# A change to a kernel

A Trainium2 kernel in raw Bass for eight cores. Each change is traced through the code before it is run; then its result is given, and at the end why.

## The inputs

From the reference program:

~~~python
kernel_name = 'mk_xattn_seq_d2_seqx_r8_d480f5'
~~~

The reference program's inputs, by name, type and shape, before any split over the cores:

~~~text
x: float32 [8, 256, 128]
ctx_1024: float32 [8, 256, 128]
fside_1x16xSxS2_0: float32 [1, 16, 256, 256]
mask_BxSxS2_bk1: bool [8, 256, 256]
mask_BxSxS2_bk0: bool [8, 256, 256]
L0_xattn_attn_2d_bias: float32 [1, 16, 256, 256]
L0_xattn_sa_wq: float32 [128, 128]
L0_xattn_sa_bq: float32 [128]
L0_xattn_sa_wk: float32 [128, 128]
L0_xattn_sa_bk: float32 [128]
L0_xattn_sa_wv: float32 [128, 128]
L0_xattn_sa_bv: float32 [128]
L0_xattn_sa_wo: float32 [128, 128]
L0_xattn_sa_bo: float32 [128]
L0_xattn_sa_g: float32 [128]
L0_xattn_sa_b: float32 [128]
L0_xattn_ca_wq: float32 [128, 128]
L0_xattn_ca_bq: float32 [128]
L0_xattn_ca_wk: float32 [128, 128]
L0_xattn_ca_bk: float32 [128]
L0_xattn_ca_wv: float32 [128, 128]
L0_xattn_ca_bv: float32 [128]
L0_xattn_ca_wo: float32 [128, 128]
L0_xattn_ca_bo: float32 [128]
L0_xattn_ca_g: float32 [128]
L0_xattn_ca_b: float32 [128]
L0_xattn_ff_w1: float32 [128, 512]
L0_xattn_ff_b1: float32 [512]
L0_xattn_ff_w2: float32 [512, 128]
L0_xattn_ff_b2: float32 [128]
L0_xattn_ff_g: float32 [128]
L0_xattn_ff_b: float32 [128]
L1_xattn_qn_w: float32 [128]
L1_xattn_qn_b: float32 [128]
L1_xattn_cn_w: float32 [128]
L1_xattn_cn_b: float32 [128]
L1_xattn_n2_w: float32 [128]
L1_xattn_n2_b: float32 [128]
L1_xattn_q_w: float32 [128, 128]
L1_xattn_kv_w: float32 [128, 256]
L1_xattn_proj_w: float32 [128, 128]
L1_xattn_proj_b: float32 [128]
L1_xattn_fc1_w: float32 [128, 512]
L1_xattn_fc1_b: float32 [512]
L1_xattn_fc2_w: float32 [512, 128]
L1_xattn_fc2_b: float32 [128]
~~~

## The kernel

This version passes the check below. Parts that the changes do not touch are left out, as marked.

~~~python
import concourse.bass as bass
from concourse import mybir
from contextlib import ExitStack
B, S, D, H, F = 8, 256, 128, 16, 512
P = 128
HD = D // H
KT = S // P
EPS = 1e-5
MASKED = -2.0 ** 100
SCALE = {"A": float(D) ** -0.5, "C": float(D) ** -0.5, "L": float(HD) ** -0.5}
CORES = 8
HALVES = S // P
NB = B * HALVES // CORES
JOBS = [("A", 0), ("C", 0), ("A", 1), ("C", 1), ("L", 0), ("L", 1)]
HG = 4
NG = H // HG
PAIR = 2
UNITS = H // PAIR
HALF_UNITS = UNITS // 2
N_UNITS = UNITS * len(JOBS)
QK = P + S
ALL, QUERIES, KEYS = slice(0, QK), slice(0, P), slice(P, QK)
PARTS = 4
Q_HI, Q_LO, K_HI, K_LO = slice(0, 2), slice(2, 4), slice(0, 4, 2), slice(1, 4, 2)
PACKS = {
# ... lines 26 to 34 left out
UNDER = {"start1": ("last", 0), "start2": ("last", 2 * P)}
NC = F // P
COLUMN = {"Aq": 0, "Ak": 1, "Cq": 2, "Ck": 3, "b1": 4, "fc1_b": 8, "Av": 12, "Cv": 13, "gK": 14, "bK": 15,
          "gQ": 16, "bQ": 17, "gN": 18, "bN": 19, "lo_rows": 20, "q_lo": 21, "k_lo": 22,
          "first_q": 23, "first_k": 27}
VECTORS = ["Ao_b", "gA", "bA", "Co_b", "gC", "bC", "ff_b2", "gF", "bF", "Lo_b", "fc2_b"]
S_BANKS, T_BANKS, STAGE_BANKS = 3, 2, 2
LEAD_S, LEAD_M = 3, 3
N_SHIFTED = 5
N_PROBS = 2
HEADS_BUFFERS = 2
WARM_UPS = 5
PLACES = {
    "tensor": {
        -3: [("first0", "A", 0), ("first1", "A", 0), ("first2", "A", 0)], -1: [("first3", "A", 0)],
        0.25: [("qk", "C", 0), ("v", "A", 0)], 1.25: [("v", "C", 0)], 1.5: [("qk", "A", 1)], 4.25: [("qk", "C", 1)],
        5.5: [("v", "C", 1)], 6.5: [("v", "A", 1)], 11: [("kT", "K", 0), ("fin", "A", 0)], 11.25: [("k", "L", 0)],
        12: [("oT", "A", 0)], 13.5: [("oproj", "A", 0)], 17.25: [("v", "L", 0)], 18.5: [("fin", "C", 0)],
        19.25: [("kT", "K", 1)], 20: [("oT", "C", 0), ("v", "L", 1), ("oproj", "C", 0)], 20.25: [("k", "L", 1)],
        22.25: [("ffT", "F", 0)], 23: [("ff1_1", "F", 0), ("ff1_0", "F", 0)], 24.25: [("ff2", "F", 0)],
        28.5: [("qT", "Q", 0)], 29: [("fin", "A", 1), ("q", "L", 0), ("oT", "A", 1), ("oproj", "A", 1)],
        33.25: [("fin", "C", 1)], 34.5: [("oT", "C", 1)], 35.25: [("oproj", "C", 1)], 37.25: [("ffT", "F", 1)],
        38.25: [("ff1_0", "F", 1), ("ff1_1", "F", 1)], 38.5: [("ff2", "F", 1)],
        40: [("fin", "L", 0), ("oT", "L", 0), ("qT", "Q", 1), ("q", "L", 1)], 42: [("oproj", "L", 0)],
        45.5: [("nT", "N", 0)], 47.5: [("fc1_1", "N", 0)],
        49: [("fc1_0", "N", 0), ("fin", "L", 1), ("oT", "L", 1), ("oproj", "L", 1), ("fc2", "N", 0), ("nT", "N", 1),
             ("fc1_0", "N", 1), ("fc1_1", "N", 1), ("fc2", "N", 1)],
    },
    "scalar": {
        0: [("parts0", "A", 0), ("parts1", "A", 0), ("parts2", "A", 0), ("parts3", "A", 0), ("qk", "C", 0),
            ("v", "A", 0)], 1: [("qk", "A", 1)], 3.5: [("v", "C", 0)], 4.25: [("qk", "C", 1)], 7.25: [("v", "C", 1)],
        8.5: [("widen", "A", 1), ("v", "A", 1)], 10: [("kT", "K", 0)], 11: [("oT", "A", 0)], 12.25: [("k", "L", 0)],
        18.25: [("v", "L", 0), ("widen", "L", 0)], 19.25: [("kT", "K", 1), ("oT", "C", 0), ("v", "L", 1)],
        21: [("k", "L", 1)], 22: [("ffT", "F", 0), ("ff1_0", "F", 0)], 27.5: [("qT", "Q", 0)], 28.5: [("q", "L", 0)],
        29.25: [("oT", "A", 1)], 30: [("widen", "L", 1)], 35: [("oT", "C", 1)], 36: [("ffT", "F", 1)],
        36.5: [("ff1_0", "F", 1)], 40: [("oT", "L", 0), ("qT", "Q", 1), ("q", "L", 1)], 45.5: [("nT", "N", 0)],
        49: [("oT", "L", 1), ("gelu_0", "N", 0), ("gelu_1", "N", 0), ("nT", "N", 1), ("gelu_0", "N", 1),
             ("gelu_1", "N", 1)],
    },
    "vector": {
        -3: [("first0", "A", 0), ("first1", "A", 0), ("parts0", "A", 0), ("parts1", "A", 0)],
        -2: [("first2", "A", 0), ("first3", "A", 0)], 0: [("parts2", "A", 0)],
        1: [("parts3", "A", 0), ("qk", "C", 0)], 4: [("qk", "A", 1), ("stats", "K", 0)], 6: [("qk", "C", 1)],
        8: [("norm", "K", 0)], 10: [("fin", "A", 0)], 12: [("k", "L", 0)], 13: [("oproj", "A", 0)],
        17: [("stats", "K", 1)], 18: [("norm", "K", 1)], 19: [("fin", "C", 0)],
        20: [("norm", "A", 0), ("oproj", "C", 0), ("norm", "C", 0)], 22: [("k", "L", 1), ("ff1_1", "F", 0)],
        25: [("ff2", "F", 0)], 26: [("norm", "F", 0), ("stats", "Q", 0), ("norm", "Q", 0)],
        29: [("fin", "A", 1), ("q", "L", 0), ("oproj", "A", 1)], 31: [("norm", "A", 1)], 34: [("fin", "C", 1)],
        36: [("oproj", "C", 1)], 38: [("norm", "C", 1), ("ff1_1", "F", 1), ("ff2", "F", 1), ("norm", "F", 1)],
        40: [("stats", "Q", 1), ("fin", "L", 0), ("norm", "Q", 1), ("q", "L", 1)], 43: [("oproj", "L", 0)],
        44: [("norm", "N", 0)], 48: [("fin", "L", 1)],
        49: [("oproj", "L", 1), ("norm", "N", 1), ("fc2", "N", 0), ("fc2", "N", 1)],
    },
    "gpsimd": {
        3: [("stats", "K", 0)], 11: [("resA", "A", 0)], 16: [("stats", "K", 1), ("resA", "A", 1)],
        18: [("oproj", "A", 0)], 19: [("norm", "A", 0), ("oproj", "C", 0)], 25: [("ff2", "F", 0)],
        26: [("stats", "Q", 0)], 28: [("oproj", "A", 1), ("norm", "F", 0)], 32: [("norm", "A", 1)],
        34: [("oproj", "C", 1)], 40: [("ff2", "F", 1), ("stats", "Q", 1)], 42: [("norm", "F", 1)],
        43: [("oproj", "L", 0)], 46: [("oproj", "L", 1)],
    },
}
KEEP_WARM = {("first2", "A", 0): 6, ("oproj", "C", 1): 1, ("q", "L", 1): 2, ("fc2", "N", 0): 3, ("oT", "L", 0): 5,
             ("v", "C", 1): 2, ("oproj", "L", 1): 4, ("k", "L", 0): 3, ("v", "A", 0): 3, ("oT", "L", 1): 4,
             ("fc1_0", "N", 0): 1}
TRANSFERS = [
    ("pack", "start"), ("pack", "start1"), ("pack", "start2"), ("pack", "values"), ("bias", "A", 2),
    ("pack", "cross"), ("row", "mask_A0"), ("bias", "A", 0), ("bias", "A", 1), ("pack", "second"), ("bias", "C", 0),
    ("bias", "A", 3), ("stack", "qk", "C", 0), ("bias", "C", 1), ("row", "mask_L0"), ("row", "c0"), ("bias", "C", 2),
    ("stack", "qk", "A", 1), ("row", "vectors"), ("row", "mask_A1"), ("pack", "late"), ("row", "x0"),
    ("stack", "qk", "C", 1), ("bias", "C", 3), ("row", "x1"), ("row", "c1"), ("stack", "k", "L", 0),
    ("stack", "k", "L", 1), ("row", "mask_L1"), ("pack", "last"),
]
SHIFTED_BY_SCALAR = [2, 3, 5, 11, 12, 16, 18, 19, 20, 23, 28, 31, 33, 35, 37, 39, 40, 43, 44, 46]
LEAD_A = 2
START = UNITS * JOBS.index(("L", 1))
AT_ONCE = (2 * JOBS.index(("C", 1)) + 1, 2 * JOBS.index(("L", 0)) + 1, 2 * JOBS.index(("L", 1)) + 1)
FIRST_STEP, LAST_STEP = -LEAD_S, N_UNITS + 1
IN_SCORE_BANKS = [("fc1_0", "N", 0), ("fc1_1", "N", 0)]
def agenda(engine, step):
    return PLACES[engine].get(step, [])
def number_stage_banks():
    places = PLACES["tensor"]
    uses = [use for step in sorted(places) for use in places[step] if use not in IN_SCORE_BANKS]
    return {use: (n % STAGE_BANKS, n // STAGE_BANKS) for n, use in enumerate(uses)} \
        | {use: (STAGE_BANKS + n, 0) for n, use in enumerate(IN_SCORE_BANKS)}
USES = number_stage_banks()
def unit_of(u):
    return u // UNITS, u % UNITS // HALF_UNITS, u % HALF_UNITS
def group_of(u, n):
    i, m, at = unit_of(u)
    if i == 0:
        return PAIR * m + n, at
    return PAIR * m + at // 2, at % 2 * 2 + n
def head(u, n):
    g, j = group_of(u, n)
    return g * HG + j
def unit_with(job, g, j):
    return (j, g % PAIR) if job == 0 else (g % PAIR * 2 + j // 2, j % 2)
KEY_BUFFER = {"C0": 0, "A1": 1, "C1": 0, "L0": 1, "L1": 0}
PARTS_BEFORE = {"L0": "C0", "L1": "A1"}
KEYS_BEFORE = {"C1": "C0", "L0": "A1", "L1": "C1"}
def ahead(step, lead):
    units = range(step, step + lead + 1) if step == START else [step + lead]
    return [u for u in units if 0 <= u < N_UNITS and not step < START <= u]
def two_layers(nc: bass.Bass, t_packs, t_x, t_c, t_mask_a, t_mask_l, t_bias_a, t_bias_c, t_vectors, t_out):
    f32, f32r, bf16, u8 = mybir.dt.float32, mybir.dt.float32r, mybir.dt.bfloat16, mybir.dt.uint8
    ALU, ACT = mybir.AluOpType, mybir.ActivationFunctionType
    with ExitStack() as ctx:
        def sb(name, shape, dt=f32):
            return ctx.enter_context(nc.sbuf_tensor(name, shape, dt))
        def bank(name):
            return ctx.enter_context(nc.psum_tensor(name, [P, 512], f32))
        def sem(name):
            return ctx.enter_context(nc.semaphore(name))
        jobs = [f"{layer}{b}" for layer, b in JOBS]
        batches = range(NB)
        packs = {n: sb(f"pack_{n}", [P, sum(w for _, w in parts)]) for n, parts in PACKS.items() if n not in UNDER}
        packed = {}
        for n, parts in PACKS.items():
            at = 0
# ... lines 155 to 164 left out
        mask = {f"{k}{b}": sb(f"mask_{k}{b}", [P, S], bf16) for k in "AL" for b in batches}
        bias = {"A": sb("bias_a", [P, UNITS, PAIR, S]), "C": sb("bias_c", [P, UNITS, PAIR, S])}
        vectors = sb("vectors", [P, len(VECTORS), D])
        identity16 = sb("identity16", [P, P], bf16)
        ones = sb("ones", [1, P])
        zeros = sb("zeros", [P, 512], bf16)
        warm_up, minus_half = sb("warm_up", [P, 1]), sb("minus_half", [P, KT])
        q_plain = {j: sb(f"q_plain_{j}", [P, P]) for j in jobs[1:] if j[0] in "AC"}
        qk_parts = {j: sb(f"qk_parts_{j}", [P, PARTS, QK], f32r) for j in jobs[1:] if j[0] in "AC"}
        for job, before in PARTS_BEFORE.items():
            qk_parts[job] = qk_parts[before]
# ... lines 176 to 178 left out
        first_stack = sb("first_stack", [P, NG, QK], f32r)
        queries = {j: sb(f"queries_{j}", [P, NG, P], f32r) for j in jobs[1:] if j[0] in "AC"}
        for job, before in PARTS_BEFORE.items():
            queries[job] = queries[before]
# ... lines 183 to 185 left out
        shifted = sb("shifted", [P, N_SHIFTED, PAIR, S])
        probsT = sb("probsT", [P, N_PROBS, HALF_UNITS, PAIR, KT, P])
        headsT_bufs = [sb(f"headsT_{n}", [P, NG, P]) for n in range(HEADS_BUFFERS)]
        headsT = {j: headsT_bufs[n % HEADS_BUFFERS] for n, j in enumerate(jobs)}
# ... lines 190 to 194 left out
        tiles = {"A": 1, "C": 1, "F": 1, "Q": 1, "K": KT, "N": 1}
# ... lines 196 to 205 left out
        def vec(name):
            return vectors[:, VECTORS.index(name), :]
        def column(name, n=0):
            return packed["columns"][:, COLUMN[name] + n:COLUMN[name] + n + 1]
# ... lines 210 to 221 left out
        stage_filled = [sem(f"stage_filled{n}") for n in range(len(stage_bank))]
        stage_read = [sem(f"stage_read{n}") for n in range(len(stage_bank))]
        first_hi_ready = sem("first_hi_ready")
        first_stacks = sem("first_stacks")
        hi_ready = {j: sem(f"hi_ready_{j}") for j in jobs}
        stacks_in = {j: [sem(f"stacks_in_{j}{g}") for g in range(NG)] for j in jobs}
        vector_steps = sem("vector_steps")
        variance_ready = {n: sem(f"variance_ready_{n}") for n in norms}
        rstd_ready = {n: sem(f"rstd_ready_{n}") for n in norms}
        centred_ready = {n: sem(f"centred_ready_{n}") for n in norms if n[0] in "ACF"}
        normed_ready = {n: sem(f"normed_ready_{n}") for n in norms}
        residual_ready = {j: sem(f"residual_ready_{j}") for j in jobs}
        base_ready = [sem(f"base_ready{b}") for b in batches]
        mask_ready = {n: sem(f"mask_ready_{n}") for n in mask}
        const_steps = sem("const_steps")
        query_bias = sem("query_bias")
        pads_ready = sem("pads_ready")
        keys_zeroed = sem("keys_zeroed")
        load = {n: sem(f"load_{n}") for n in [*PACKS, "vectors"]}
        load |= {f"{n}{b}": sem(f"load_{n}{b}") for n in ("x", "c", "mask_A", "mask_L") for b in batches}
        bias_in = {k: [sem(f"bias_in_{k}{n}") for n in range(NG)] for k in "AC"}
        stored = sem("stored")
        def stage_taken(eng, use):
            at, before = USES[use]
            eng.wait_ge(stage_read[at], before + 1)
        def stage_full(eng, use):
            at, before = USES[use]
            eng.wait_ge(stage_filled[at], before + 1)
            return stage_bank[at], stage_read[at]
        def stage_free(eng, use):
            at, before = USES[use]
            if before:
                eng.wait_ge(stage_read[at], before)
            return stage_bank[at], stage_filled[at]
        def source_of(layer, b):
            return {"A": (xT[b], xT[b]), "C": (xT[b], cT[b])}[layer] if layer != "L" \
                else (normedT[f"Q{b}"][:], normedT[f"K{b}"][:])
        def hidden_tiles(stage):
            first = int(stage[-1]) * NC // 2
            return range(first, first + NC // 2)
        def weighed_at(u):
            half, at = divmod(u - HALF_UNITS, HALF_UNITS)
            if half < 0 or half >= 2 * len(JOBS):
                return None
            if half in AT_ONCE:
                return (half, range(PAIR * KT)) if at == 0 else None
            return (half, (2 * at, 2 * at + 1)) if at < 2 else None
        def bias_of(layer, h):
            g, j = divmod(h, HG)
            return bias["A"][:, g // PAIR * HALF_UNITS + j, g % PAIR, :] if layer == "A" else bias["C"][:, h // PAIR, h % PAIR, :]
        def all_stacks(layer):
            return 16 * HG if layer == "L" else 16 * (HG + 1)
        def shifted_heads(u):
            by_scalar = sum(v <= u for v in SHIFTED_BY_SCALAR)
            return PAIR * (u + 1) - by_scalar, by_scalar
        def run(step):
            for u in range(FIRST_STEP, LAST_STEP + 1):
                step(u)
        block = ctx.enter_context(nc.Block())
        @block.sync
        def _(sp):
            def get(to, source, name):
                sp.dma_start(to, source).then_inc(load[name], 16)
            def pack(name):
                if name in ("late", "last"):
                    sp.wait_ge(first_stacks, NG)
                get(packs[name][:, :], t_packs[name], name)
            def load_rows(name):
                to, source = {
                    "x": (lambda b: (x_tok[b][:], t_x[b])),
                    "c": (lambda b: (c_tok[b][:], t_c[b].rearrange("(t p) d -> p t d", p=P))),
                    "mask_A": (lambda b: (mask8[f"A{b}"][:], t_mask_a[b])),
                    "mask_L": (lambda b: (mask8[f"L{b}"][:], t_mask_l[b])),
                    "vector": (lambda b: (vectors[:], t_vectors.rearrange("(a n) d -> a n d", a=1)
                                          .broadcast_to([P, len(VECTORS), D]))),
                }[name[:-1]](0 if name == "vectors" else int(name[-1]))
                get(to, source, name)
            def stack(*use):
                stage_taken(sp, use)
                job = f"{use[1]}{use[2]}"
                if job in KEYS_BEFORE:
                    sp.wait_ge(scores_ready, UNITS * (jobs.index(KEYS_BEFORE[job]) + 1))
                else:
                    sp.wait_ge(keys_zeroed, 3)
                keys, parts = keys_apart[KEY_BUFFER[job]], qk_parts[job]
                for g in range(NG):
                    if use[1] != "L":
                        rows = slice(g * HG * HD, (g + 1) * HG * HD)
                        sp.dma_start(queries[job][:, g, :].bitcast(f32), parts[rows, :, QUERIES].bitcast(f32))\
                            .then_inc(stacks_in[job][g], 16)
                    for j in range(HG):
                        rows = slice((g * HG + j) * HD, (g * HG + j + 1) * HD)
                        sp.dma_start(keys[32 * j:32 * j + 32, g, j, :].bitcast(f32), parts[rows, :, KEYS].bitcast(f32))\
                            .then_inc(stacks_in[job][g], 16)
            def load_bias(k, n):
                source = {"A": t_bias_a, "C": t_bias_c}[k]
                units = slice(2 * n, 2 * n + 2)
                sp.dma_start(bias[k][:, units, :, :], source[:, units, :, :]).then_inc(bias_in[k][n], 16)
            moves = {"pack": pack, "bias": load_bias, "stack": stack, "row": load_rows}
            for what, *of in TRANSFERS:
                moves[what](*of)
# ... lines 323 to 327 left out
        def _(pe):
            def scores(u):
                i, m, j = unit_of(u)
                (layer, b), job = JOBS[i], jobs[i]
                out = score_bank[u % S_BANKS]
                if layer == "L" and m == j == 0:
                    stage_taken(pe, ("q", layer, b))
                if i == 0 and j == 0:
                    pe.wait_ge(first_stacks, PAIR * (m + 1))
                elif i and j % 2 == 0:
                    pe.wait_ge(stacks_in[job][PAIR * m + j // 2], all_stacks(layer))
                if u >= S_BANKS:
                    pe.wait_ge(maxima_ready, PAIR * (u - S_BANKS + 1))
                if layer == "A":
                    if m == j == 0:
                        pe.wait_ge(const_steps, 4)
# ... lines 344 to 346 left out
                if i:
                    g, first = group_of(u, 0)
                    pe.matmul(out[:].rearrange("p (n s) -> p n s", n=PAIR), queries[job][:, g, :],
                              keys_apart[KEY_BUFFER[job]][:, g, first:first + PAIR, :],
                              start=layer != "A", stop=True, skip_group_check=True).then_inc(scores_ready, 1)
                    return
                rows = slice(32 * j, 32 * j + 32)
# ... lines 354 to 372 left out
            def weigh_values(half, parts):
                i, m = divmod(half, 2)
                job = jobs[i]
                if 0 in parts:
                    pe.wait_ge(exps_ready, HALF_UNITS * (half + 1))
                    if half >= 2:
                        pe.wait_ge(heads_copied, half - 1)
# ... lines 380 to 393 left out
            def project(out, use):
                stage, layer, b = use
                q_in, k_in = source_of(layer, b)
                if stage in ("qk", "k"):
                    last = pe.matmul(out[:, KEYS], packed[layer + "k"], k_in, start=True, stop=True)
                if stage == "qk":
                    last = pe.matmul(out[:, QUERIES], packed[layer + "q"], q_in[:, 0:P], start=True, stop=True)
                if stage == "q":
                    for g in range(NG):
                        last = pe.matmul(out[:, g * P:(g + 1) * P], packed["Lq"][:, g * P:(g + 1) * P], q_in,
                                         start=True, stop=True)
                if stage == "v":
                    for kt in range(KT):
                        last = pe.matmul(out[:, kt * D:(kt + 1) * D], k_in[:, kt * P:(kt + 1) * P],
                                         packed[layer + "v"], start=True, stop=True)
                return last
            def project_first(out, g):
                for cols, which in ((QUERIES, "q"), (KEYS, "k")):
                    last = pe.matmul(out[:, cols], packed[f"{which}{g}"], xT[0][:, 0:cols.stop - cols.start],
                                     start=True, stop=True)
                return last
            def transposes(out, sources):
                for n, source in enumerate(sources):
                    last = pe.transpose(out[:, n * P:(n + 1) * P], source, identity)
                return last
            def dense(use):
# ... lines 420 to 426 left out
                if stage == "ff2":
                    pe.wait_ge(load["vectors"], 16)
                    pe.matmul(out[:, 0:D], ones[:], vectors[0:1, VECTORS.index("ff_b2"), :], start=True, stop=False)
                if stage.startswith("first"):
                    pe.wait_ge(load["start"], 16)
                    if stage != "first0":
                        pe.wait_ge(load["start1" if stage == "first1" else "start2"], 16)
                elif stage in ("qk", "v") and k in "AC":
                    pe.wait_ge(load["start" if b == 0 else "second"], 16)
                    if k == "C":
                        pe.wait_ge(load["cross"], 16)
# ... lines 438 to 444 left out
                elif stage in ("kT", "qT", "nT", "ffT"):
                    norm = f"C{b}" if stage == "ffT" else name
                    pe.wait_ge(normed_ready[norm], 1)
                else:
                    before = {"q": [("qT", "Q", b)], "oT": [("fin", k, b)], "oproj": [("oT", k, b)],
                              "ff1_0": [("ffT", k, b)], "ff1_1": [("ffT", k, b)], "fc1_0": [("nT", k, b)],
                              "fc1_1": [("nT", k, b)], "ff2": [], "fc2": []}
                    for use_before in before[stage]:
                        stage_taken(pe, use_before)
                    pe.wait_ge(load["last" if k in "LN" else "late"], 16)
                if stage in ("qk", "q", "k", "v"):
                    last = project(out, use)
                elif stage.startswith("first"):
# ... lines 458 to 460 left out
                elif stage == "oT":
                    last = transposes(out, [attended[name][:].rearrange("p h c -> p (h c)")])
                elif stage == "oproj":
                    last = pe.matmul(out[:, 0:D], attendedT[name][:], packed[k + "o"], start=True, stop=True)
                elif stage in ("ffT", "qT", "kT", "nT"):
                    last = transposes(out, [normed[norm][:, t, :] for t in range(tiles[norm[0]])])
                elif stage in ("ff2", "fc2"):
                    w, fed_by = (packed["w2"], "ff1") if stage == "ff2" else (packed["fc2"], "fc1")
                    for c in range(NC):
                        if c % (NC // 2) == 0:
                            stage_taken(pe, (f"{fed_by}_{2 * c // NC}", k, b))
                        last = pe.matmul(out[:, 0:D], hiddenT[b][:, c, :], w[:, c * D:(c + 1) * D],
                                         start=stage == "fc2" and c == 0, stop=c == NC - 1)
                else:
                    w, source = (packed["w1"], normedT[f"C{b}"]) if k == "F" else (packed["fc1"], normedT[name])
                    for n, c in enumerate(hidden_tiles(stage)):
                        last = pe.matmul(out[:, n * P:(n + 1) * P], w[:, c * P:(c + 1) * P], source[:],
                                         start=True, stop=True)
                last.then_inc(filled, 1)
            def step(u):
                if u == START:
                    weigh_values(*weighed_at(u))
                for use in agenda("tensor", u):
                    dense(use)
                for v in ahead(u, LEAD_S):
                    scores(v)
                for use in agenda("tensor", u + 0.25):
                    dense(use)
                if 0 <= u < N_UNITS:
                    turn(u)
                for use in agenda("tensor", u + 0.5):
                    dense(use)
                if weighed_at(u) and u != START:
                    weigh_values(*weighed_at(u))
            pe.wait_ge(const_steps, 1)
            for _ in range(WARM_UPS):
                pe.matmul(turn_bank[0][:], zeros[:, 0:P], zeros[:], start=True, stop=True)
            run(step)
        @block.vector
        def _(dve):
            steps = [0]
            def noted(instruction):
                instruction.then_inc(vector_steps, 1)
                steps[0] += 1
            def settled():
                dve.wait_ge(vector_steps, steps[0])
            def maximum(u):
                i, m, j = unit_of(u)
                (layer, b), job = JOBS[i], jobs[i]
                if layer in "AC" and b == 0 and j % 2 == 0:
                    dve.wait_ge(bias_in[layer][u % UNITS // 2], 16)
                if layer == "L" and m == j == 0:
                    dve.wait_ge(mask_ready[job], 1)
                if u >= N_SHIFTED:
                    dve.wait_ge(turned, u - N_SHIFTED + 1)
                dve.wait_ge(scores_ready, u + 1)
                for n in range(PAIR):
                    h = head(u, n)
                    dve.tensor_tensor_reduce(
                        out=shifted[:, u % N_SHIFTED, n, :], in0=score_bank[u % S_BANKS][:, n * S:(n + 1) * S],
                        in1=mask[job][:] if layer == "L" else bias_of(layer, h),
                        scale=-1.0, scalar=3.0e38, op0=ALU.add, op1=ALU.min,
                        accum_out=neg_max[job][:, h:h + 1]).then_inc(maxima_ready, 1)
            def rows_of(name):
                k, b = name[0], int(name[1:])
                if k == "K":
                    return lambda t: c_tok[b][:, t, :]
                return lambda t: normed[f"F{b}"][:, 0, :] if k == "Q" else summed[name][:]
            def statistics(name):
                for t in range(tiles[name[0]]):
                    noted(dve.bn_stats(out=stats[name][:, t, :], in_=rows_of(name)(t)))
                settled()
                for t in range(tiles[name[0]]):
                    noted(dve.bn_aggr(out=mean_var[name][:, t, :], in_=stats[name][:, t, :]))
                settled()
                dve.tensor_scalar(mean_var[name][:, :, 1], mean_var[name][:, :, 1], EPS, None, ALU.add)\
                    .then_inc(variance_ready[name], 1)
                if name[0] in "ACF":
                    dve.scalar_tensor_tensor(out=centred[name][:], in0=rows_of(name)(0), scalar=mean_var[name][:, 0, 0:1],
                                             in1=vec("g" + name[0]), op0=ALU.subtract, op1=ALU.mult)\
                        .then_inc(centred_ready[name], 1)
            def normalise(name):
                k = name[0]
                dve.wait_ge(rstd_ready[name], 1)
                if k in "ACF":
                    dve.wait_ge(centred_ready[name], 1)
                    last = dve.scalar_tensor_tensor(out=normed[name][:, 0, :], in0=centred[name][:], scalar=rstd[name][:],
                                                    in1=vec("b" + k), op0=ALU.mult, op1=ALU.add)
                else:
                    for t in range(tiles[k]):
                        last = dve.tensor_scalar(normed[name][:, t, :], rows_of(name)(t), mean_var[name][:, t, 0:1],
                                                 rstd[name][:, t:t + 1], ALU.subtract, ALU.mult)
                last.then_inc(normed_ready[name], 1)
            def dense(use):
                stage, k, b = use
                name = f"{k}{b}"
                if stage in ("qk", "k"):
                    at, _ = USES[use]
                    source, read = stage_bank[at], stage_read[at]
                    parts = qk_parts[name]
                    if stage == "qk":
                        dve.wait_ge(hi_ready[name], 1)
                        dve.tensor_tensor(parts[:, Q_LO, QUERIES],
                                          q_plain[name][:].unsqueeze(1).broadcast_to([P, 2, P]),
                                          parts[:, Q_HI, QUERIES].bitcast(f32), op=ALU.subtract)
                    dve.wait_ge(hi_ready[name], 2 if stage == "qk" else 1)
                    keys = source[:, KEYS].unsqueeze(1).broadcast_to([P, 2, S])
                    to, hi = parts[:, K_LO, KEYS], parts[:, K_HI, KEYS].bitcast(f32)
                    if k == "L":
                        last = dve.tensor_tensor(to, keys, hi, op=ALU.subtract)
                    else:
                        last = dve.scalar_tensor_tensor(out=to, in0=keys, scalar=column(k + "k"), in1=hi, op0=ALU.add,
                                                        op1=ALU.subtract)
# ... lines 574 to 590 left out
                elif stage == "q":
                    at, _ = USES[use]
                    dve.wait_ge(hi_ready[name], 2)
                    dve.wait_ge(scores_ready, UNITS * (jobs.index(PARTS_BEFORE[name]) + 1))
                    dve.scalar_tensor_tensor(out=queries[name][:],
                                             in0=stage_bank[at][:].rearrange("p (g q) -> p g q", g=NG),
# ... lines 597 to 612 left out
                elif stage == "oproj":
                    source, read = stage_full(dve, use)
                    dve.wait_ge(residual_ready[name], 1)
                    norm = f"N{b}" if k == "L" else name
                    total = dve.tensor_tensor(summed[norm][:], source[:, 0:D], residual[name][:], op=ALU.add)
                    total.then_inc(read, 1)
                    stage_taken(dve, use)
                    if k == "A" and b == 0:
                        dve.wait_ge(load["vectors"], 16)
                    statistics(norm)
                elif stage == "ff1_1":
# ... lines 624 to 635 left out
                elif stage == "stats":
                    if k == "Q":
                        dve.wait_ge(normed_ready[f"F{b}"], 1)
                    else:
                        dve.wait_ge(load[f"c{b}"], 16)
                    statistics(name)
# ... lines 642 to 647 left out
            def step(u):
                for use in agenda("vector", u):
                    dense(use)
                for v in ahead(u, LEAD_M):
                    maximum(v)
# ... lines 653 to 659 left out
                dve.tensor_scalar(at, at, SCALE["A"], None, ALU.mult).then_inc(query_bias, 1)
# ... lines 661 to 664 left out
        def _(act):
            def exponentials(u):
                half, j = divmod(u, HALF_UNITS)
                act.wait_ge(turned, u + 1)
                if j == 0 and half >= N_PROBS:
                    act.wait_ge(heads_ready, half - N_PROBS + 1)
                act.activation(probsT[:, half % N_PROBS, j, :, :, :].rearrange("p n t q -> p (n t q)"),
                               turn_bank[u % T_BANKS][:], ACT.Exp).then_inc(exps_ready, 1)
            def shift(u):
                i, m, j = unit_of(u)
                h = head(u, 1)
                at = shifted[:, u % N_SHIFTED, 1, :]
                act.wait_ge(maxima_ready, PAIR * (u + 1))
                act.activation(at, at, ACT.Identity, bias=neg_max[jobs[i]][:, h:h + 1], scale=-1.0)\
                    .then_inc(shifted_ready_act, 1)
            def copy_heads(half):
                i, m = divmod(half, 2)
                groups = slice(PAIR * m, PAIR * (m + 1))
                act.wait_ge(heads_ready, half + 1)
                if m == 0 and i >= HEADS_BUFFERS:
                    stage_full(act, ("fin", *JOBS[i - HEADS_BUFFERS]))
                act.activation(headsT[jobs[i]][:, groups, :].rearrange("p g q -> p (g q)"),
                               head_bank[:, PAIR * m * P:PAIR * (m + 1) * P], ACT.Copy).then_inc(heads_copied, 1)
            def dense(use):
                stage, k, b = use
                name = f"{k}{b}"
                if stage in ("qk", "k"):
                    source, _ = stage_full(act, use)
                    if k == "L":
# ... lines 694 to 698 left out
                    if k == "L":
                        act.activation(to, keys, ACT.Copy).then_inc(hi_ready[name], 1)
                    else:
                        act.wait_ge(query_bias, 3)
                        queries = source[:, QUERIES]
                        act.activation(q_plain[name][:], queries, ACT.Identity, bias=column(k + "q"), scale=SCALE[k])
                        act.activation(qk_parts[name][:, Q_HI, QUERIES], queries.unsqueeze(1).broadcast_to([P, 2, P]),
                                       ACT.Identity, bias=column(k + "q"), scale=SCALE[k]).then_inc(hi_ready[name], 1)
                        act.activation(to, keys, ACT.Identity, bias=column(k + "k")).then_inc(hi_ready[name], 1)
                elif stage.startswith("parts"):
                    g = int(stage[-1])
# ... lines 710 to 727 left out
                elif stage == "oT":
                    source, read = stage_full(act, use)
                    if k == "L":
                        last = act.activation(attendedT[name][:], source[:, 0:P], ACT.Copy)
                    else:
                        last = act.activation(attendedT[name][:], source[:, 0:P], ACT.Identity, bias=column(k + "v"))
                    last.then_inc(read, 1)
                elif stage == "ffT":
                    source, read = stage_full(act, use)
                    act.activation(normedT[f"C{b}"][:], source[:, 0:P], ACT.Copy).then_inc(read, 1)
                elif stage in ("qT", "kT", "nT"):
                    source, read = stage_full(act, use)
                    act.activation(normedT[name][:], source[:, 0:tiles[k] * P], ACT.Identity, bias=column("b" + k),
                                   scale=column("g" + k)).then_inc(read, 1)
                elif stage in ("ff1_0", "gelu_0", "gelu_1"):
                    source, read = stage_full(act, (stage.replace("gelu", "fc1"), k, b))
                    func, bias_name = (ACT.Relu, "b1") if k == "F" else (ACT.Gelu, "fc1_b")
                    for n, c in enumerate(hidden_tiles(stage)):
                        last = act.activation(hiddenT[b][:, c, :], source[:, n * P:(n + 1) * P], func,
                                              bias=column(bias_name, c))
                    last.then_inc(read, 1)
                elif stage == "widen":
                    act.wait_ge(load[f"mask_{name}"], 16)
                    act.activation(mask[name][:], mask8[name][:], ACT.Copy, scale=MASKED).then_inc(mask_ready[name], 1)
            def step(u):
# ... lines 753 to 759 left out
                if u >= 0:
# ... lines 761 to 764 left out
                    for use in agenda("scalar", u + 0.5):
                        dense(use)
                    if weighed_at(u) and PAIR * KT - 1 in weighed_at(u)[1] and u != START:
                        copy_heads(weighed_at(u)[0])
            act.wait_ge(pads_ready, 1)
# ... lines 770 to 776 left out
        def _(pool):
            def shift(u):
                i, m, j = unit_of(u)
                for n in range(1 if u in SHIFTED_BY_SCALAR else PAIR):
                    h = head(u, n)
                    at = shifted[:, u % N_SHIFTED, n, :]
                    pool.wait_ge(maxima_ready, PAIR * u + n + 1)
                    pool.tensor_scalar(at, at, -1.0, neg_max[jobs[i]][:, h:h + 1], ALU.mult, ALU.add)\
                        .then_inc(shifted_ready, 1)
            def inverse_root(name):
                pool.wait_ge(variance_ready[name], 1)
                pool.tensor_tensor(rstd[name][:], mean_var[name][:, :, 1], minus_half[:, 0:tiles[name[0]]], op=ALU.pow)\
                    .then_inc(rstd_ready[name], 1)
            def dense(use):
                stage, k, b = use
                name = f"{k}{b}"
                if stage == "oproj":
                    inverse_root(f"N{b}" if k == "L" else name)
                    if k == "L":
                        pool.tensor_tensor(base[b][:], summed[f"N{b}"][:], vec("fc2_b"), op=ALU.add)\
                            .then_inc(base_ready[b], 1)
                elif stage in ("stats", "ff2"):
                    inverse_root(name)
                elif stage == "norm" and k in "AF":
                    job, its_bias = {"A": (f"C{b}", "Co_b"), "F": (f"L{b}", "Lo_b")}[k]
                    pool.wait_ge(normed_ready[name], 1)
                    pool.tensor_tensor(residual[job][:], normed[name][:, 0, :], vec(its_bias), op=ALU.add)\
                        .then_inc(residual_ready[job], 1)
                elif stage == "resA":
                    pool.wait_ge(load[f"x{b}"], 16)
                    pool.wait_ge(load["vectors"], 16)
                    pool.tensor_tensor(residual[name][:], x_tok[b][:], vec("Ao_b"), op=ALU.add)\
                        .then_inc(residual_ready[name], 1)
                elif stage == "widen":
                    widen(k, b)
            def widen(k, b):
                name = f"{k}{b}"
                pool.wait_ge(load[f"mask_{name}"], 16)
                pool.tensor_scalar(mask[name][:], mask8[name][:], MASKED, None, ALU.mult).then_inc(mask_ready[name], 1)
            def step(u):
                for use in agenda("gpsimd", u):
                    dense(use)
                for v in ahead(u, LEAD_M):
                    shift(v)
            pool.memset(warm_up[:], 0.0).then_inc(pads_ready, 1)
            pool.memset(minus_half[:], -0.5).then_inc(pads_ready, 1)
            for job in jobs:
                pool.memset(values[job][:, :, :, HD:HD + 1], 1.0).then_inc(pads_ready, 1)
            pool.memset(keys_apart[0][:, 2:4].bitcast(f32), 0.0).then_inc(keys_zeroed, 1)
            pool.wait_ge(pads_ready, len(jobs) + 2)
            widen("A", 0)
            run(step)
def kernel(**inputs):
    import numpy as np
    import concourse.bacc as bacc
    from concourse.bass_utils import run_bass_kernel_spmd
    a = {k: np.asarray(v) for k, v in inputs.items()}
    l0, l1 = "L0_xattn_", "L1_xattn_"
    kv = a[l1 + "kv_w"]
    def by_rows(w):
        return w.reshape(F // P, P, D).transpose(1, 0, 2).reshape(P, F)
    names = [l0 + n for n in ("sa_bq", "sa_bk", "ca_bq", "ca_bk", "ff_b1")] + [l1 + "fc1_b"] \
        + [l0 + n for n in ("sa_bv", "ca_bv")] + [l1 + n for n in ("cn_w", "cn_b", "qn_w", "qn_b", "n2_w", "n2_b")]
    part = np.arange(P) % PARTS
    lo_parts = [np.where(lo, at, 0.0).astype(np.float32)[None]
                for lo, at in ((part >= PARTS // 2, SCALE["L"]), (part >= PARTS // 2, 1.0), (part % 2 == 1, 1.0))]
    by_group = [np.repeat(a[l0 + n], PARTS).reshape(NG, P) for n in ("sa_bq", "sa_bk")]
    columns = np.concatenate([a[n].reshape(-1, P) for n in names] + lo_parts + by_group, axis=0).T
    rows = {"Ao_b": l0 + "sa_bo", "Co_b": l0 + "ca_bo", "Lo_b": l1 + "proj_b", "gA": l0 + "sa_g", "bA": l0 + "sa_b",
            "gC": l0 + "ca_g", "bC": l0 + "ca_b", "gF": l0 + "ff_g", "bF": l0 + "ff_b", "ff_b2": l0 + "ff_b2",
            "fc2_b": l1 + "fc2_b"}
    parts = {"columns": columns, "identity": np.eye(P, dtype=np.float32), "Lk": kv[:, :D], "Lv": kv[:, D:],
             "Lq": np.repeat(a[l1 + "q_w"], PARTS, axis=1), "Lo": a[l1 + "proj_w"], "w1": a[l0 + "ff_w1"],
             "w2": by_rows(a[l0 + "ff_w2"]), "fc1": a[l1 + "fc1_w"], "fc2": by_rows(a[l1 + "fc2_w"])}
    parts |= {k + n: a[f"{l0}{layer}_w{n}"] for k, layer in (("A", "sa"), ("C", "ca")) for n in "qkvo"}
    for g in range(NG):
        heads = slice(g * HG * HD, (g + 1) * HG * HD)
        parts |= {f"{n}{g}": np.repeat(a[f"{l0}sa_w{n}"][:, heads], PARTS, axis=1) for n in "qk"}
    vectors = np.stack([a[rows[n]] for n in VECTORS])
    def own_first(array, half, axis):
        parts = np.split(array, HALVES, axis=axis)
        return np.concatenate(parts[half:] + parts[:half], axis=axis)
    def by_heads(array):
        return array.transpose(1, 0, 2).reshape(P, UNITS, PAIR, S)
    def by_units(array):
        return array.reshape(2, PAIR, HG, P, S).transpose(3, 0, 2, 1, 4).reshape(P, UNITS, PAIR, S)
    in_maps = []
    for core in range(CORES):
        first, half = core // HALVES * NB, core % HALVES
        own, q = slice(first, first + NB), slice(half * P, (half + 1) * P)
        for b in range(NB):
            parts[f"xT{b}"] = own_first(a["x"][first + b].T, half, 1)
            parts[f"cT{b}"] = a["ctx_1024"][first + b].T
        arrays = {"pack_" + n: np.concatenate([parts[part] for part, _ in members], axis=1)
                  for n, members in PACKS.items()}
        arrays |= {
            "x": a["x"][own, q], "c": a["ctx_1024"][own],
            "mask_self": own_first(a["mask_BxSxS2_bk1"][own, q], half, 2), "mask_cross": a["mask_BxSxS2_bk0"][own, q],
            "bias_self": by_units(own_first(a["fside_1x16xSxS2_0"][0][:, q], half, 2)),
            "bias_cross": by_heads(a[l0 + "attn_2d_bias"][0][:, q]), "vectors": vectors,
        }
        in_maps.append({"in_" + n: np.ascontiguousarray(v) for n, v in arrays.items()})
    nc = bacc.Bacc("TRN2", target_bir_lowering=False, num_devices=CORES)
    args = [nc.dram_tensor(n, v.shape, mybir.dt.from_np(v.dtype), kind="ExternalInput").ap()
            for n, v in in_maps[0].items()]
    out = nc.dram_tensor("out", (NB, P, D), mybir.dt.float32, kind="ExternalOutput").ap()
    two_layers(nc, dict(zip(PACKS, args)), *args[len(PACKS):], out)
    r = run_bass_kernel_spmd(nc, in_maps, core_ids=list(range(CORES)))
    out = np.empty((B, S, D), dtype=np.float32)
    for core in range(CORES):
        first, half = core // HALVES * NB, core % HALVES
        out[first:first + NB, half * P:(half + 1) * P] = r.results[core]["out"]
    return out
~~~

## The check

Each version is built for the chip and then run in the instruction-level simulator with its race detector on. The run must end, and the outputs must be finite and agree with the reference within bounds. A version can fail by a data race, a semaphore race, a deadlock, NaN or inf, wrong values, a read of memory that it has not written, or a refusal by the build. The simulator fills memory that was never written with NaN and refuses most reads of bytes that still belong to an earlier tile.

## Change 1, to the kernel above

~~~diff
--- before.py
+++ after.py
@@ -268,7 +268,7 @@
             return (half, (2 * at, 2 * at + 1)) if at < 2 else None
         def bias_of(layer, h):
             g, j = divmod(h, HG)
-            return bias["A"][:, g // PAIR * HALF_UNITS + j, g % PAIR, :] if layer == "A" else bias["C"][:, h // PAIR, h % PAIR, :]
+            return bias[layer][:, g // PAIR * HALF_UNITS + j, g % PAIR, :]
         def all_stacks(layer):
             return 16 * HG if layer == "L" else 16 * (HG + 1)
         def shifted_heads(u):
@@ -507,8 +507,11 @@
             def maximum(u):
                 i, m, j = unit_of(u)
                 (layer, b), job = JOBS[i], jobs[i]
-                if layer in "AC" and b == 0 and j % 2 == 0:
+                if i == 0 and j % 2 == 0:
                     dve.wait_ge(bias_in[layer][u % UNITS // 2], 16)
+                if layer == "C" and b == 0 and j == 0:
+                    for n in range(PAIR * m, PAIR * m + PAIR):
+                        dve.wait_ge(bias_in[layer][n], 16)
                 if layer == "L" and m == j == 0:
                     dve.wait_ge(mask_ready[job], 1)
                 if u >= N_SHIFTED:
@@ -856,8 +859,6 @@
     def own_first(array, half, axis):
         parts = np.split(array, HALVES, axis=axis)
         return np.concatenate(parts[half:] + parts[:half], axis=axis)
-    def by_heads(array):
-        return array.transpose(1, 0, 2).reshape(P, UNITS, PAIR, S)
     def by_units(array):
         return array.reshape(2, PAIR, HG, P, S).transpose(3, 0, 2, 1, 4).reshape(P, UNITS, PAIR, S)
     in_maps = []
@@ -873,7 +874,7 @@
             "x": a["x"][own, q], "c": a["ctx_1024"][own],
             "mask_self": own_first(a["mask_BxSxS2_bk1"][own, q], half, 2), "mask_cross": a["mask_BxSxS2_bk0"][own, q],
             "bias_self": by_units(own_first(a["fside_1x16xSxS2_0"][0][:, q], half, 2)),
-            "bias_cross": by_heads(a[l0 + "attn_2d_bias"][0][:, q]), "vectors": vectors,
+            "bias_cross": by_units(a[l0 + "attn_2d_bias"][0][:, q]), "vectors": vectors,
         }
         in_maps.append({"in_" + n: np.ascontiguousarray(v) for n, v in arrays.items()})
     nc = bacc.Bacc("TRN2", target_bir_lowering=False, num_devices=CORES)
~~~

### Trace

1. Hunks in order.
   - `bias_of`: layer C now indexes `bias["C"]` by slot `g // PAIR * HALF_UNITS + j`, index `g % PAIR`.
   - `maximum`: the per-two-unit wait stays for job A0 only. Layer C, b == 0, j == 0 now waits on `bias_in["C"][2m]` and `[2m+1]`.
   - `by_heads` is removed on the host.
   - `in_bias_cross` is packed by `by_units`; its shape stays [P, 8, 2, 256].

2. Host layout against `bias_of`. `reshape(2, PAIR, HG, P, S)` splits h = 8a + 4n + j, and `transpose(3, 0, 2, 1, 4)` puts it at slot 4a + j, index n. With g = 2a + n, `bias_of` reads slot 4·(g//2) + j, index g % 2. Head 0 is at (0,0), head 6 (g=1, j=2) at (2,1), and head 15 (g=3, j=3) at (7,1). Both sides agree, so the values would be right. `by_heads` had one caller, and that line was changed.

3. Which slots does each unit of C0 read? For i = 1, `group_of` gives g = 2m + at//2, j = at%2·2 + n.
   - u=8 (m=0, at=0): slots 0, 1, index 0.
   - u=9: slots 2, 3, index 0.
   - u=10: slots 0, 1, index 1.
   - u=12 (m=1, at=0): slots 4, 5; u=13: slots 6, 7; u=15: slots 6, 7, index 1.
   `load_bias(k, n)` fills slots 2n and 2n+1. Half m therefore needs chunks 2m and 2m+1, exactly what the new loop waits for. Each chunk has its own semaphore, raised by one DMA of 16, so no increment is confused with another. C1 reads later on the same engine, after those waits. No bias read is uncovered.

4. Operands: `in1` is still a [P, S] fp32 SBUF slice with unit step, and `in0` is the score bank. One PSUM tensor input is legal on VectorE. Nothing changes in size.

5. Does A0 keep its waits? At i = 0, j = 0 and 2, u % 8 // 2 gives 0, 1, 2, 3 for u = 0, 2, 4, 6. This matches slots 4m + at. Unchanged.

6. Are the C chunks issued early enough? The relevant SP order in `TRANSFERS` is: bias C 0, bias A 3, stack qk C 0, bias C 1, mask_L0, c0, bias C 2, stack qk A 1, vectors, mask_A1, late, x0, stack qk C 1, bias C 3. At u=8 the DVE waits for chunks 0 and 1. Chunk 1 stands behind stack qk C 0, whose `stage_taken` is met by the DVE's own ("qk","C",0) at vector step 1. `maximum(8)` runs at step 5. That wait can be met.

7. At u=12 (vector step 9) the DVE waits for chunks 2 and 3. Chunk 2 stands ahead of stack qk A 1 and is not blocked by it. Chunk 3 is issued only after `stack("qk", "C", 1)`. Inside that call, job "C1" is in `KEYS_BEFORE` with "C0", so SP executes `sp.wait_ge(scores_ready, UNITS * (jobs.index(KEYS_BEFORE[job]) + 1))` = 8·2 = 16. Does that need anything from `maximum(12)`?

8. `scores_ready` rises by one per unit: `.then_inc(scores_ready, 1)` for i ≥ 1. The i = 0 emission is left out, but the consumer's `dve.wait_ge(scores_ready, u + 1)` fixes the same count. Value 16 needs `scores(15)`. That call first executes `pe.wait_ge(maxima_ready, PAIR * (u - S_BANKS + 1))` = 2·13 = 26. `maxima_ready` gets two increments per unit, so units 0 to 11 give 24. Values 25 and 26 come from `maximum(12)`, which is now stopped at `dve.wait_ge(bias_in["C"][3], 16)`.

9. The cycle is: DVE at u=12 waits for bias chunk 3; SP waits for `scores_ready` ≥ 16 before issuing that chunk; PE at u=15 waits for `maxima_ready` ≥ 26; DVE supplies it only from u=12. Is there a second source for any of these? Chunk 3 of C is in `TRANSFERS` once and loaded only by `load_bias` on SP. The parts of `scores` left out do not remove the printed 26 wait, and `START` = 40 reorders nothing near 12. There is no way around.

10. Did the former wait have this cycle? It waited at u=12 for chunk 12 % 8 // 2 = 2 and first needed chunk 3 at u=14. Units 12 and 13 then raised `maxima_ready` to 28, `scores(15)` ran, SP passed 16 and issued chunk 3. The old index left two units of room; the new layout, with its wait at j == 0, removes them.

11. Ranking: layout and coverage close, and no race appears. The three-way wait of step 9 holds on every schedule, because all counts are fixed and each queue issues in order. It strikes before any output is stored. The forecast is that the run stalls with DVE at unit 12, PE at unit 15 at the latest, and SP at the second cross stack: a deadlock.

Verdict before the run: it deadlocks (chance of passing: 2 in 100).

### Result

The version deadlocked.

~~~text
DeadlockException: Deadlock detected!
simulate(): machine quiescent with 12 timeline(s) still parked — deadlock:
  Core 0: SP waits for PE, PE waits for ACT, ACT waits for DVE, DVE waits for SP.
  Core 0: SP is stuck at I-119 (DMACopy, kernel.py:310): scores_ready (Sem100) is 15 and must be >= 16. PE I-439 (Matmult, kernel.py:349) would add 1, but comes 2 instructions after I-436, where PE is stuck; 32 more instructions would add to it.
  Core 0: PE is stuck at I-436 (EventSemaphore, just before kernel.py:417): stage_read0 (Sem112) is 6 and must be >= 7. ACT I-1690 (Activation, kernel.py:736) would add 1, but comes 2 instructions after I-1686, where ACT is stuck; 20 more instructions would add to it.
  Core 0: ACT is stuck at I-1686 (Activation, kernel.py:681): maxima_ready (Sem101) is 24 and must be >= 26. DVE I-2144 (ISA, kernel.py:52
~~~

## Trying a fix

Step 9 found the cycle: SP's `scores_ready`, 15 of 16, withholds C chunk 3. ACT's `maxima_ready`, 24 of 26, needs `maximum(12)`. PE stops earlier than forecast, on `stage_read0`, 6 of 7. DVE's line is cut. Chunk 3 must be issued before that stack.

~~~diff
--- before.py
+++ after.py
@@ -102,5 +102,5 @@
     ("bias", "A", 3), ("stack", "qk", "C", 0), ("bias", "C", 1), ("row", "mask_L0"), ("row", "c0"), ("bias", "C", 2),
     ("stack", "qk", "A", 1), ("row", "vectors"), ("row", "mask_A1"), ("pack", "late"), ("row", "x0"),
-    ("stack", "qk", "C", 1), ("bias", "C", 3), ("row", "x1"), ("row", "c1"), ("stack", "k", "L", 0),
+    ("bias", "C", 3), ("stack", "qk", "C", 1), ("row", "x1"), ("row", "c1"), ("stack", "k", "L", 0),
     ("stack", "k", "L", 1), ("row", "mask_L1"), ("pack", "last"),
 ]
~~~

Chunk 3 is now issued before SP waits for 16 scores, so `maximum(12)` can raise `maxima_ready` to 26. Earlier SP waits concern stages that vector steps 1 and 4 finish, `keys_zeroed` and `first_stacks`; none needs unit 12. The load writes its slots once, under its own semaphore, and every count and size stays. Later transfers keep their order. The remaining risk is a hidden fault in left-out lines, which looks small. Chance of passing: 95 in 100.

The patched version passed the check.

The run confirms that the cycle is gone and the outputs agree; the patched version was not run on a chip. The patch cures the fault: it moves one transfer and keeps the new layout and its waits. It gives up only the C1 stack's place ahead of chunk 3 in SP's queue. The try's account of vector steps 1 and 4 rests partly on left-out lines, where the stage reads are raised.

## Why change 1 failed

The rule comes from the code: each queue runs its waits in order, so a load must not stand behind a wait that its own consumer can satisfy only after it has had the data, unless another line supplies the data. Before the change, DVE first needed the last chunk two units later, after the progress that SP was waiting for. A chip would hang too; the Trainium skill's "Debugging Trainium Hangs" lists unsatisfiable semaphore waits as a cause.

The trace in hindsight. Steps 7 to 9 decided it, and the patched version, which only reorders one load, bears them out.

Step 9 is false in one edge, "PE at u=15 waits for `maxima_ready` ≥ 26": PE stopped earlier in its step 12, on `stage_read0`, before reaching that wait. The trace never followed the tensor agenda, where `("oT", "A", 0)` precedes `scores(15)`. By the numbering in `USES`, the seventh read of stage bank 0 is that of `("fin", "A", 0)`, which the vector agenda places at step 10, behind `maximum(12)` at step 9; so this stop also leads back to DVE. The 26 wait would still have blocked PE, so the verdict stood without it.

Step 8 leaned on the unprinted emission for i = 0, units 0 to 7; the reported 15 agrees with its count. Step 10's account of the old order matches the original kernel passing.

To carry over. When a layout change makes a consumer need a later chunk sooner, walk the loading queue's order and check whether that chunk's DMA stands behind a wait that needs progress the consumer makes only after it has waited for that chunk, including other work queued ahead on the engines between.
